# A change to a kernel

A Trainium2 kernel in raw Bass. Each change is traced through the code before it is run; then its result is given, and at the end why.

## The kernel

This version passes the check below. Parts that the changes do not touch are left out, as marked.

~~~python
import concourse.bass as bass
from concourse import mybir
from contextlib import ExitStack
P = 128
G = 16
GE = G * P
SLOTS = 3
QUAD = 4
QUADS = G // QUAD
NT = 125
BANK = 512
BIG = 1e30
C_IN = 128
HID = 64
ROW1 = HID + 2
HEADS = 8
HD = C_IN // HEADS
FF = 512
EPS_LN = 1e-5
EPS_SM = 1e-16
# ... lines 21 to 42 left out
def build(nc, t, out):
# ... lines 44 to 46 left out
    ds = bass.ds
    N = t["x"].shape[0]
# ... lines 49 to 51 left out
    NW = N + P
    assert NG >= 2 * SLOTS
    _, CONST = constants()
# ... lines 55 to 71 left out
    def dram(name, shape, dt=fp32):
        return nc.dram_tensor(name, shape, dt, kind="Internal").ap()
    def sbuf(ctx, name, shape, dt=fp32):
        return ctx.enter_context(nc.sbuf_tensor(f"{name}_{ctx.number}", list(shape), dt))
    def psum(ctx, name, shape):
        return ctx.enter_context(nc.psum_tensor(f"{name}_{ctx.number}", list(shape), fp32))
    def sem(ctx, name):
        ctx.semaphores.append(nc.alloc_semaphore(f"{name}_{ctx.number}"))
        return ctx.semaphores[-1]
    def wait(eng, semaphore, value):
        if not isinstance(value, int) or value > 0:
            eng.wait_ge(semaphore, value)
    def wait_apart(eng, semaphore, value, past):
        if not isinstance(value, int):
            value = eng.to_reg(value)
        eng.wait_ge(*past)
        wait(eng, semaphore, value)
    def spread(ap, *dims):
        return bass.AP(ap.tensor, ap.offset, [list(ap.ap[0]), *[list(d) for d in dims]])
    def over_partitions(ap, n):
        return bass.AP(ap.tensor, ap.offset, [[0, n], *[list(d) for d in ap.ap]])
# ... lines 93 to 111 left out
        def turn(self, i):
            self.i, self.at = i, 0
# ... lines 114 to 123 left out
        def link(self, instruction, apart=False):
            self.note(instruction)
            self.settle(apart)
# ... lines 127 to 137 left out
    x1 = dram("x1", (N, C_IN))
    x2 = dram("x2", (N, C_IN))
    x3 = dram("x3", (N, C_IN))
    h1_T = dram("h1_T", (C_IN, N))
    q_rows = dram("q_rows", (NW, C_IN))
    kv_rows = dram("kv_rows", (N, 2 * C_IN))
# ... lines 144 to 146 left out
    PIECES = 2
    BLOCK = -(-N // (PIECES * G))
# ... lines 149 to 151 left out
    acc = sbuf(whole, "acc", [P, 2, NW])
# ... lines 153 to 155 left out
    ident, iota, ones = const("ident"), const("iota"), const("ones")
    def turns_of(S):
        assert N % (NT * S) == 0
        return N // (NT * S)
    def halves_of(S):
        return range(0, (S + 1) // 2), range((S + 1) // 2, S)
    def parts_loop(eng, turns, part):
        def turn(i):
            part((i, 0), None if isinstance(i, int) and i == 0 else (i - 1, 1))
            part((i, 1), (i, 0))
# ... lines 166 to 171 left out
    def parts_ahead_loop(eng, turns, part):
        def turn(i):
            last = isinstance(i, int) and i == turns - 1
            part((i, 1), (i, 0), None if isinstance(i, int) and i == 0 else (i - 1, 1))
            part(None if last else (i + 1, 0), (i, 1), (i, 0))
# ... lines 177 to 183 left out
    def node_rows(table, b):
        return table[ds(b * NT, NT), :]
    class Norm:
# ... lines 187 to 191 left out
        def statistics(self, chain, x):
            chain.link(nc.vector.bn_stats(self.stats[:], x), apart=True)
            return nc.vector.bn_aggr(self.mean_var[:], self.stats[:])
        def root(self, eps):
            return nc.scalar.activation(self.std[:], self.mean_var[:, 1:2], ACT.Sqrt, bias=eps)
        def scale(self, chain, y, x):
            chain.link(nc.vector.reciprocal(self.rstd[:], self.std[:]))
            return nc.vector.tensor_scalar(y, x, self.mean_var[:, 0:1], self.rstd[:], ALU.subtract, ALU.mult)
# ... lines 200 to 205 left out
    WIDE = 4
    TURN = WIDE * NT
    assert N % TURN == 0
    def turn_rows(table, i):
        return table[i * TURN:(i + 1) * TURN, :].rearrange("(p s) c -> p s c", s=WIDE)
    def of_tile(columns, s):
        return columns[:, s:TURN:WIDE]
    def prepare_and_first():
        TURNS = N // TURN
        TILES = NCH // P
        GROUPS = [range(a, min(a + WIDE, TILES)) for a in range(0, TILES, WIDE)]
# ... lines 217 to 220 left out
        with Phase() as ctx:
            W = dict(w=sbuf(ctx, "w", [C_IN, HID]), w_T=sbuf(ctx, "w_T", [HID, C_IN]), a=sbuf(ctx, "a", [HID, 2]),
                     to_dst=sbuf(ctx, "to_dst", [C_IN, P]), to_src=sbuf(ctx, "to_src", [C_IN, HID + 1]))
            eps = sbuf(ctx, "eps", [NT, 1])
# ... lines 225 to 230 left out
            h_T = [sbuf(ctx, f"h_T{n}", [C_IN, TURN]) for n in range(2)]
# ... lines 232 to 242 left out
            turned = [psum(ctx, f"turned{n}", [P, BANK]) for n in range(2)]
# ... lines 244 to 248 left out
            consts_in, weights_in, pads_set = (sem(ctx, n) for n in ("consts_in", "weights_in", "pads_set"))
            w_turned, w_T_copied, wa_ready, weights_ready = (
                sem(ctx, n) for n in ("w_turned", "w_T_copied", "wa_ready", "weights_ready"))
            x_in = [sem(ctx, f"x_in{n}") for n in range(3)]
            rows_stored = [sem(ctx, f"rows_stored{n}") for n in range(2)]
            stats_ready, var_ready, std_ready, rstd_ready, y_ready, h_T_turned, h_T_ready, products, rows_ready = (
# ... lines 255 to 257 left out
            steps, group_ready, unit_turned, unit_ready, edges_stored, rest_stored = (
                sem(ctx, n) for n in ("steps", "group_ready", "unit_turned", "unit_ready", "edges_stored", "rest_stored"))
# ... lines 260 to 264 left out
            with nc.Block() as block:
                @block.sync
                def _(sp):
# ... lines 268 to 271 left out
                    def load_x(i):
                        sp.dma_start(x[i % 3][:], turn_rows(t["x"], i)).then_inc(x_in[i % 3], 16)
# ... lines 274 to 276 left out
                        def load(to, ap):
                            loads_of[n] += 16
                            sp.dma_start(to, ap).then_inc(edges_in[n], 16)
# ... lines 280 to 320 left out
                def _(dve):
# ... lines 322 to 328 left out
                    def statistics(i):
# ... lines 330 to 337 left out
                    def scale(i):
# ... lines 339 to 347 left out
                    def link(instruction):
                        done[0] += 1
                        instruction.then_inc(steps, 1)
                        dve.wait_ge(steps, done[0])
# ... lines 352 to 367 left out
                    def unit_out(u):
                        n, part = UNITS[u]
                        a, b = GROUPS[n].start * P, GROUPS[n].stop * P
                        to = (idx_out, *loc_out)[part][:, a:b]
# ... lines 372 to 391 left out
                def _(act):
                    def root(i):
                        act.wait_ge(var_ready, i + 1)
                        nc.scalar.activation(std[i % 2][:], mean_var[i % 2][:, :, 1], ACT.Sqrt, bias=eps[:]).then_inc(std_ready, 1)
                    def relu(i):
                        act.wait_ge(h_T_turned, i + 1)
                        wait(act, products, i - 1)
                        nc.scalar.activation(h_T[i % 2][:], turned[i % 2][:, 0:TURN], ACT.Relu).then_inc(h_T_ready, 1)
# ... lines 400 to 412 left out
                    def store_unit(u):
                        n, part = UNITS[u]
                        cols = slice(GROUPS[n].start * P, GROUPS[n].stop * P)
# ... lines 416 to 430 left out
                def _(pe):
# ... lines 432 to 437 left out
                    def turn_y(i):
                        pe.wait_ge(y_ready, i + 1)
                        wait(pe, h_T_ready, i - 1)
                        for s in range(WIDE):
                            last = nc.tensor.transpose(of_tile(turned[i % 2], s), y[i % 2][:, s, :], ident[0:NT, 0:NT])
                        last.then_inc(h_T_turned, 1)
# ... lines 444 to 463 left out
    def nodes_second():
        S = 5
        TURNS = turns_of(S)
        HALVES = halves_of(S)
        with Phase() as ctx:
            W = gat_weights(ctx, t["L0_gnn_W2"], t["L0_gnn_a_src2"], t["L0_gnn_a_dst2"], HID, C_IN)
            bias = sbuf(ctx, "bias", [NT, HID])
            sums = [sbuf(ctx, f"sums{s}", [ROW1, NT]) for s in range(S)]
            rden = [sbuf(ctx, f"rden{s}", [NT, 1]) for s in range(S)]
            rows = [sbuf(ctx, f"rows{s}", [NT, ROW1]) for s in range(S)]
            h_T = [sbuf(ctx, f"h_T{s}", [HID, NT]) for s in range(S)]
            bank = [psum(ctx, f"bank{s}", [P, BANK]) for s in range(S)]
            node_ps = [bank[s][0:NT, 0:ROW1] for s in range(S)]
            h_T_ps = [bank[s][0:HID, ROW1:ROW1 + NT] for s in range(S)]
            dst_ps = [bank[s][:, ROW1 + NT:ROW1 + 2 * NT] for s in range(S)]
            src_ps = [bank[s][0:NT, ROW1 + 2 * NT:ROW1 + 2 * NT + 1] for s in range(S)]
            weights_in, w_turned, w_T_copied = (sem(ctx, n) for n in ("weights_in", "w_turned", "w_T_copied"))
            wa_ready, weights_ready = (sem(ctx, n) for n in ("wa_ready", "weights_ready"))
            steps = [[sem(ctx, f"steps{n}_{half}") for half in range(2)] for n in range(2)]
            stored = [sem(ctx, f"stored{s}") for s in range(S)]
            sums_ready, node_ready, h_ready, h_T_turned, h_T_ready, products, rows_ready = (
                sem(ctx, n) for n in ("sums_ready", "node_ready", "h_ready", "h_T_turned", "h_T_ready",
                                      "products", "rows_ready"))
            with nc.Block() as block:
                @block.sync
                def _(sp):
# ... lines 490 to 493 left out
                    def turn(i):
                        for s in range(S):
                            sp.wait_ge(rows_ready, i * S + s + 1)
                            sp.wait_ge(weights_in, 64)
                            sp.dma_start(node_rows(table1, i * S + s), rows[s][:]).then_inc(stored[s], 16)
                    turns_loop(sp, TURNS, turn)
                    for s in range(S):
                        sp.wait_ge(stored[s], 16 * TURNS)
                @block.vector
                def _(dve):
# ... lines 504 to 509 left out
                    nc.vector.tensor_copy(W["to_dst"][:], spread(W["wa_ps"][:, 1:2], [0, P])).then_inc(weights_ready, 1)
                    def normalise(i, half, chain):
                        for s in HALVES[half]:
                            dve.wait_ge(node_ready, i * S + s + 1)
                            wait(dve, stored[s], i * 16)
# ... lines 515 to 520 left out
                            nc.vector.tensor_scalar(h, h, 0.0, None, ALU.max).then_inc(h_ready, 1)
                    chains = [[Chain(dve, steps[n][half]) for half in range(2)] for n in range(2)]
                    def part(first, second):
                        if first:
                            one = chains[0][first[1]]
                            one.turn(first[0])
                            normalise(*first, one)
                    parts_loop(dve, TURNS, part)
                @block.scalar
                def _(act):
                    act.wait_ge(weights_ready, 1)
                    def copy_sums(i, half):
                        for s in HALVES[half]:
                            wait(act, node_ready, i * S - S + s + 1)
                            nc.scalar.activation(sums[s][:], acc[0:ROW1, 0, ds((i * S + s) * NT, NT)], ACT.Copy).then_inc(sums_ready, 1)
                    def copy_h(i, half):
                        for s in HALVES[half]:
                            act.wait_ge(h_T_turned, i * S + s + 1)
                            nc.scalar.activation(h_T[s][:], h_T_ps[s], ACT.Copy).then_inc(h_T_ready, 1)
                    def copy_products(i, half):
                        for s in HALVES[half]:
                            act.wait_ge(products, i * S + s + 1)
                            nc.scalar.activation(acc[:, 1, ds((i * S + s) * NT, NT)], dst_ps[s], ACT.Copy)
                            nc.scalar.activation(rows[s][:, HID:HID + 1], src_ps[s], ACT.Copy).then_inc(rows_ready, 1)
                    def part(first, second):
                        if first:
                            copy_sums(*first)
                        if second:
                            copy_h(*second)
                            copy_products(*second)
                    parts_loop(act, TURNS, part)
                @block.tensor
                def _(pe):
                    pe.wait_ge(weights_in, 64)
                    nc.tensor.transpose(W["w_T_ps"][:], W["w"][:], ident[0:HID, 0:HID]).then_inc(w_turned, 1)
                    pe.wait_ge(w_T_copied, 1)
                    nc.tensor.matmul(W["wa_ps"][:], W["w_T"][:], W["a"][:], start=True, stop=True).then_inc(wa_ready, 1)
                    pe.wait_ge(weights_ready, 1)
                    def turn_sums(i, half):
                        for s in HALVES[half]:
                            pe.wait_ge(sums_ready, i * S + s + 1)
                            wait(pe, rows_ready, i * S - S + s + 1)
                            nc.tensor.transpose(node_ps[s], sums[s][:], ident[0:ROW1, 0:ROW1]).then_inc(node_ready, 1)
                    def turn_h(i, half):
                        for s in HALVES[half]:
                            wait_apart(pe, h_ready, i * S + s + 1, (weights_ready, 1))
                            nc.tensor.transpose(h_T_ps[s], rows[s][:, 0:HID], ident[0:NT, 0:NT]).then_inc(h_T_turned, 1)
                    def multiply(i, half):
                        for s in HALVES[half]:
                            pe.wait_ge(h_T_ready, i * S + s + 1)
                            nc.tensor.matmul(src_ps[s], h_T[s][:], W["to_src"][:, 0:1],
                                             start=True, stop=True)
                            nc.tensor.matmul(dst_ps[s], W["to_dst"][:], h_T[s][:], start=True, stop=True).then_inc(products, 1)
# ... lines 574 to 580 left out
                    parts_loop(pe, TURNS, part)
    def by_feature(ap):
        return ap.rearrange("(f a) -> f a", a=1)
    def head_major_to_dim_major(ap):
        return spread(ap, [1, HD], [HD, HEADS])
    def load_by_dim(load, to, ap, n):
        for d in range(HD):
            load(to[d * HEADS:(d + 1) * HEADS, :], bass.AP(ap.tensor, ap.offset + d * n, [[HD * n, HEADS], [1, n]]))
    class Rows:
        def __init__(self, ctx, name, eps):
            buffers = lambda n, *shape: [sbuf(ctx, f"{name}_{n}{m}", list(shape)) for m in range(2)]
            self.eps = eps
            self.stats = buffers("stats", NT, WIDE, 6)
            self.mean_var = buffers("mean_var", NT, WIDE, 2)
            self.std, self.rstd, self.shift = (buffers(n, NT, WIDE) for n in ("std", "rstd", "shift"))
            self.stats_ready, self.var_ready, self.std_ready, self.rstd_ready, self.shift_ready = (
                sem(ctx, f"{name}_{n}") for n in ("stats_ready", "var_ready", "std_ready", "rstd_ready", "shift_ready"))
        def statistics(self, dve, n, rows):
            for s in range(WIDE):
                last = nc.vector.bn_stats(self.stats[n % 2][:, s, :], rows[:, s, :])
            last.then_inc(self.stats_ready, 1)
            dve.wait_ge(self.stats_ready, n + 1)
            for s in range(WIDE):
                last = nc.vector.bn_aggr(self.mean_var[n % 2][:, s, :], self.stats[n % 2][:, s, :])
            last.then_inc(self.var_ready, 1)
        def root(self, act, n):
            act.wait_ge(self.var_ready, n + 1)
            nc.scalar.activation(self.std[n % 2][:], self.mean_var[n % 2][:, :, 1], ACT.Sqrt, bias=self.eps[:]).then_inc(self.std_ready, 1)
        def factors(self, dve, n, shift=True):
            dve.wait_ge(self.std_ready, n + 1)
            nc.vector.reciprocal(self.rstd[n % 2][:], self.std[n % 2][:]).then_inc(self.rstd_ready, 1)
            dve.wait_ge(self.rstd_ready, n + 1)
            if shift:
                nc.vector.scalar_tensor_tensor(self.shift[n % 2][:], self.mean_var[n % 2][:, :, 0], -1.0, self.rstd[n % 2][:],
                                               ALU.mult, ALU.mult).then_inc(self.shift_ready, 1)
        def act_scale(self, act, n, to, rows, kind=ACT.Identity):
            act.wait_ge(self.shift_ready, n + 1)
            for s in range(WIDE):
                last = nc.scalar.activation(to[:, s, :], rows[:, s, :], kind,
# ... lines 620 to 630 stand in the diff
            b_qkv = sbuf(ctx, "b_qkv", [NT, QKV])
# ... lines 632 to 794 stand in the diff
        def __init__(self, ctx, heads, begun):
            self.heads, self.rows, self.begun = heads, heads * G, begun
            H, R = self.heads, self.rows
            self.start = [sbuf(ctx, f"start{n}", [R, P]) for n in range(SLOTS)]
            self.end = [sbuf(ctx, f"end{n}", [R, P]) for n in range(SLOTS)]
            self.one = [sbuf(ctx, f"one{n}", [H, G]) for n in range(SLOTS)]
            self.score = sbuf(ctx, "score", [P, R])
            self.run_max = sbuf(ctx, "run_max", [R, P])
            self.shift = sbuf(ctx, "shift", [R, P])
            self.last = sbuf(ctx, "last", [R, G])
            self.over_chunks = [sbuf(ctx, f"over_chunks{n}", [H, G + 1]) for n in range(SLOTS)]
            self.before = sbuf(ctx, "before", [R, 1])
            self.before_all = sbuf(ctx, "before_all", [R, G])
            self.expo = sbuf(ctx, "expo", [R, P + 1])
            self.exps = sbuf(ctx, "exps", [R, P + 1])
            self.scales = sbuf(ctx, "scales", [R, G])
            self.rescale = [sbuf(ctx, f"rescale{n}", [P, G]) for n in range(SLOTS)]
            self.turned = psum(ctx, "turned", [R, P])
            self.small = psum(ctx, "small", [P, 3 * G + R])
            if heads == 1:
                self.pick_chunk, self.pick_head = const("ident", R, G), const("ones", R, 1)
                self.pick_row, self.pick_feature = const("ones", 1, R), const("ones", R, P)
            else:
                self.pick_chunk, self.pick_head = const("chunk_of_row"), const("head_of_row")
                self.pick_row, self.pick_feature = const("row_of_head", H), const("feature_of_row")
            names = ("score_ready", "turned_ready", "last_ready", "by_head", "running", "by_row",
                     "shifted", "exps_ready", "scales_ready", "by_edge", "weights_ready")
            (self.score_ready, self.turned_ready, self.last_ready, self.by_head, self.running,
             self.by_row, self.shifted, self.exps_ready, self.scales_ready, self.by_edge,
             self.weights_ready) = (sem(ctx, n) for n in names)
            self.structure_in = [sem(ctx, f"structure_in{n}") for n in range(SLOTS)]
            self.LOADS = 3
        def load(self, sp, g, slot):
# ... lines 828 to 830 left out
            rows = chunk_starts(g) if H == 1 else seg_start[ds(g * G, G), :, :].rearrange("c h e -> (c h) e")
            sp.dma_start(self.start[slot][:], rows).then_inc(mine, 16)
            sp.dma_start(self.end[slot][:, 0:P - 1], rows[:, 1:P]).then_inc(mine, 16)
            sp.dma_start(self.one[slot][:], over_partitions(one_seg[ds(g * G, G)], H)).then_inc(mine, 16)
# ... lines 835 to 838 left out
        def dve_last(self, dve, chain, g, slot):
            dve.wait_ge(self.structure_in[slot], (uses(g, slot) + 1) * (16 * self.LOADS))
            dve.wait_ge(self.turned_ready, g + 1)
            chain.link(nc.vector.tensor_tensor_scan(self.run_max[:], self.start[slot][:], self.turned[:], -BIG, ALU.add, ALU.max))
            nc.vector.tensor_scalar(self.last[:], self.pick_chunk, self.run_max[:, P - 1:P], None, ALU.mult).then_inc(self.last_ready, 1)
        def dve_running(self, dve, chain, g, slot):
# ... lines 845 to 848 left out
            nc.vector.tensor_tensor_scan(now[:, 1:G + 1], self.one[slot][:], self.small[0:H, 0:G], before[:, G:G + 1], ALU.add, ALU.max).then_inc(self.running, 1)
        def dve_before(self, dve, chain, g):
            dve.wait_ge(self.by_row, g + 1)
            chain.note(nc.vector.tensor_tensor(self.before_all[:], self.small[0:self.rows, G:2 * G], self.pick_chunk, ALU.mult))
        def dve_pick_before(self, chain):
            chain.settle()
            chain.note(nc.vector.tensor_reduce(self.before[:], self.before_all[:], axis=AX.X, op=ALU.add))
        def dve_maxima(self, chain, slot):
            chain.settle()
            chain.note(nc.vector.tensor_tensor_scan(self.run_max[:], self.start[slot][:], self.turned[:], self.before[:], ALU.add, ALU.max))
        def dve_shifts(self, chain, slot):
            back = lambda ap: spread(ap[:, P - 1:P], [-1, P])
            chain.settle()
            chain.note(nc.vector.tensor_tensor_scan(back(self.shift), back(self.end[slot]), back(self.run_max), -BIG, ALU.add, ALU.max))
# ... lines 863 to 872 left out
        def dve_scales(self, dve, g):
            dve.wait_ge(self.exps_ready, g + 1)
            nc.vector.tensor_scalar(self.scales[:], self.pick_chunk, self.exps[:, P:P + 1], None, ALU.mult).then_inc(self.scales_ready, 1)
        def pe_turn(self, pe, g):
            pe.wait_ge(self.begun, 1)
            pe.wait_ge(self.score_ready, g + 1)
            nc.tensor.transpose(self.turned[:], self.score[:], ident).then_inc(self.turned_ready, 1)
# ... lines 880 to 928 left out
        _, values = nc.values_load_multi_w_load_instructions(
            base[0:1, ds(c, n)], engines=engines, min_val=0, max_val=N,
            skip_runtime_bounds_check_because="a dst, or N for padding")
        return values
    def edges_gat(first):
        with Phase() as ctx:
# ... lines 935 to 952 left out
            first, steps = sem(ctx, "first"), sem(ctx, "steps")
            distance, hot_ready, summed, added = (sem(ctx, n) for n in ("distance", "hot_ready", "summed", "added"))
            AFTER = {1: "score", 3: "last", 5: "running", 7: "shift", 11: "scales", 14: "weights"}
            with nc.Block() as block:
# ... lines 957 to 976 left out
                def _(pool):
                    pool_gathers_in_line(pool, idx_in, summed, G, table1, idx, rows)
                @block.vector
                def _(dve):
# ... lines 981 to 1002 left out
                    def add(g, slot, k, at):
# ... lines 1004 to 1052 left out
                def _(act):
                    act.wait_ge(fixed_in, 48)
                    def one_hot(g, slot, j):
# ... lines 1056 to 1062 left out
                        for n in range(QUAD):
                            k = j * QUAD + n
                            last = nc.scalar.activation(hot[j % 2][:, n, :], hot[j % 2][:, n, :], ACT.Relu,
                                                        bias=weight[slot][:, k:k + 1], scale=minus[slot][:, k:k + 1])
# ... lines 1067 to 1099 left out
    def edges_transformer():
        with Phase() as ctx:
# ... lines 1102 to 1118 left out
            steps, distance, hot_ready, hot_T_turned, hot_T_ready, q_expanded, multiplied = (
                sem(ctx, n) for n in ("steps", "distance", "hot_ready", "hot_T_turned", "hot_T_ready",
                                      "q_expanded", "multiplied"))
# ... lines 1122 to 1126 left out
            with nc.Block() as block:
# ... lines 1128 to 1157 left out
                def _(pool):
                    pool_gathers(pool, begun, idx_in, summed, G, kv_rows, idx, rows, parts=QUADS)
                @block.vector
                def _(dve):
# ... lines 1162 to 1180 left out
                    def add(g, slot, j, n, at):
# ... lines 1182 to 1340 left out
        TURNS = N // TURN
# ... lines 1342 to 1370 left out
            den_ready, rden_ready = sem(ctx, "den_ready"), sem(ctx, "rden_ready")
            h_in, x_in, x_stored = ([sem(ctx, f"{n}{m}") for m in range(3)] for n in ("h_in", "x_in", "x_stored"))
            h_stored, z_stored = ([sem(ctx, f"{n}{m}") for m in range(2)] for n in ("h_stored", "z_stored"))
# ... lines 1374 to 1400 left out
                    def load_x(n):
                        sp.dma_start(x[n % 3][:], turn_rows(x1, n)).then_inc(x_in[n % 3], 16)
# ... lines 1403 to 1445 left out
                    def shift_x(n):
                        pool.wait_ge(x_in[n % 3], 16 * (n // 3 + 1))
                        nc.gpsimd.tensor_tensor(x[n % 3][:], x[n % 3][:], over_tiles(shift2), ALU.add).then_inc(x_shifted, 1)
# ... lines 1449 to 1575 left out
                    def project(n):
                        pe.wait_ge(conv_ready, n + 1)
                        pe.wait_ge(h_in[n % 3], 16 * (n // 3 + 1))
                        wait(pe, r_ready, n)
                        nc.tensor.matmul(r_T_ps, w_out[:], conv[n % 2][:], start=True, stop=False)
                        nc.tensor.matmul(r_T_ps, w_res[:], h_T[n % 3][:], start=False, stop=True).then_inc(projected, 1)
# ... lines 1582 to 1614 left out
                    def turn_y(n):
                        pe.wait_ge(y_ready, n + 1)
                        pe.wait_ge(out2_ready, min(n + 3, TURNS))
                        to_columns(back_ps, y[n % 2]).then_inc(y_turned, 1)
# ... lines 1619 to 1696 left out
                def _(pool):
                    pool_gathers_in_line(pool, idx_in, messages, QUADS, zs_rows, idx, rows)
# ... lines 1699 to 1772 left out
        S = 5
        TURNS = turns_of(S)
        HALVES = halves_of(S)
# ... lines 1776 to 1791 left out
            weights_in, eps_set = (sem(ctx, n) for n in ("weights_in", "eps_set"))
# ... lines 1793 to 1811 left out
                    def load_x(b, s):
                        sp.dma_start(x[s][:], node_rows(x2, b)).then_inc(x_in[s], 16)
# ... lines 1814 to 1832 left out
                    def part(first, second):
                        if first:
                            next_z(*first)
                        if second:
                            store(*second)
# ... lines 1838 to 1858 left out
                    def scale(i, half, chain):
                        for s in HALVES[half]:
                            dve.wait_ge(std_ready, i * S + s + 1)
                            norm[s].scale(chain, h[s][:], xn[s][:]).then_inc(y_ready, 1)
# ... lines 1863 to 1884 left out
                    def root(i, half):
                        for s in HALVES[half]:
                            act.wait_ge(var_ready, i * S + s + 1)
                            norm[s].root(eps[:]).then_inc(std_ready, 1)
                    def relu(i, half):
                        for s in HALVES[half]:
                            act.wait_ge(y_ready, i * S + s + 1)
                            nc.scalar.activation(h[s][:], h[s][:], ACT.Relu).then_inc(h_ready, 1)
# ... lines 1893 to 1940 left out
                def _(sp):
                    sp.dma_start(idx[:], src_idx).then_inc(idx_in, 16)
                    sp.dma_start(base[:], win_base.rearrange("(a c) -> a c", a=1)).then_inc(fixed_in, 16)
                    groups_loop(sp, lambda g, slot: load_edges(sp, g, slot, local, dst_local, local_in, hot_ready))
                @block.gpsimd
                def _(pool):
                    pool_gathers_in_line(pool, idx_in, summed, G, h3_rows, idx, rows)
# ... lines 1948 to 1988 left out
        S = 5
        TURNS = turns_of(S)
        HALVES = halves_of(S)
# ... lines 1992 to 1999 left out
            x_in, stored = ([sem(ctx, f"{n}{s}") for s in range(S)] for n in ("x_in", "stored"))
            sums_ready, turned, out_ready = (sem(ctx, n) for n in ("sums_ready", "turned", "out_ready"))
# ... lines 2002 to 2004 left out
                    def load_x(b, s):
                        sp.dma_start(x[s][:], node_rows(x3, b)).then_inc(x_in[s], 16)
# ... lines 2007 to 2035 left out
                    def part(first, second):
                        if second:
                            result(*second)
# ... lines 2039 to 2047 left out
                    def part(first, second):
                        if first:
                            copy_sums(*first)
# ... lines 2051 to 2059 left out
                    def part(first, second):
                        if first:
                            turn_sums(*first)
# ... lines 2063 to 2089 left out
~~~

## The check

Each version is built for the chip and then run in the instruction-level simulator with its race detector on. The run must end, and the outputs must be finite and agree with the reference within bounds. A version can fail by a data race, a semaphore race, a deadlock, NaN or inf, wrong values, a read of memory that it has not written, or a refusal by the build. The simulator fills memory that was never written with NaN and refuses most reads of bytes that still belong to an earlier tile. The race detector takes semaphore waits and drains, with what follows from them, as order. Queue order serves between TensorE's matmuls and transposes, except in the row-tile case below; on another engine it does not order a compute instruction's write after an earlier compute instruction's read, whatever the distance. It also counts as data races, when nothing orders them, two engines on one PSUM bank and 32-partition quadrant, reads included; two matmuls from different row tiles of one tiling mode into one bank and quadrant; and two Pool instructions in which different Q7 cores both read or both write the same 16 partitions, the cores being counted from each operand's start partition. A wait on an engine's compute instruction covers its earlier compute instructions. Most reads of SBUF or PSUM bytes last written under another tensor's name are refused, padding included.

## Change 1, to the kernel above

~~~diff
--- before.py
+++ after.py
@@ -620,11 +620,9 @@
                                             bias=self.shift[n % 2][:, s:s + 1], scale=self.rstd[n % 2][:, s:s + 1])
             return last
     def nodes_third():
-        S = 4
-        TURNS = turns_of(S)
-        HALVES = halves_of(S)
+        TURNS = N // TURN
+        QKV = 3 * C_IN
         with Phase() as ctx:
-            QKV = 3 * C_IN
             w_gat = sbuf(ctx, "w_gat", [ROW1, C_IN + 1])
             bias = sbuf(ctx, "bias", [NT, C_IN])
             w_qkv = sbuf(ctx, "w_qkv", [C_IN, QKV])
@@ -632,163 +630,180 @@
             w_v_raw = sbuf(ctx, "w_v_raw", [C_IN, C_IN])
             b_v_raw = sbuf(ctx, "b_v_raw", [NT, C_IN])
             eps = sbuf(ctx, "eps", [NT, 1])
-            sums = [sbuf(ctx, f"sums{s}", [ROW1, NT]) for s in range(S)]
-            rden = [sbuf(ctx, f"rden{s}", [NT, 1]) for s in range(S)]
-            x = [sbuf(ctx, f"x{s}", [NT, C_IN]) for s in range(S)]
-            xn = [sbuf(ctx, f"xn{s}", [NT, C_IN]) for s in range(S)]
-            norm = [Norm(ctx, "norm", s) for s in range(S)]
-            h = [sbuf(ctx, f"h{s}", [NT, C_IN]) for s in range(S)]
-            h_T = [sbuf(ctx, f"h_T{s}", [C_IN, NT]) for s in range(S)]
-            qkv = [sbuf(ctx, f"qkv{s}", [NT, QKV]) for s in range(S)]
-            bank = [psum(ctx, f"bank{s}", [P, BANK]) for s in range(S)]
-            conv_ps = [bank[s][0:NT, 0:C_IN + 1] for s in range(S)]
-            h_T_ps = [bank[s][:, C_IN + 1:C_IN + 1 + NT] for s in range(S)]
-            qkv_ps = [psum(ctx, f"qkv_ps{s}", [NT, QKV]) for s in range(S)]
-            weights_in, weights_ready = (sem(ctx, n) for n in ("weights_in", "weights_ready"))
-            steps = [[sem(ctx, f"steps{n}_{half}") for half in range(2)] for n in range(2)]
-            x_in = [sem(ctx, f"x_in{s}") for s in range(S)]
-            stored = [sem(ctx, f"stored{s}") for s in range(S)]
-            x_stored = [sem(ctx, f"x_stored{s}") for s in range(S)]
-            sums_ready, conv_ready, var_ready, std_ready, y_ready, h_T_turned, h_T_ready, projected, qkv_ready = (
-                sem(ctx, n) for n in ("sums_ready", "conv_ready", "var_ready", "std_ready", "y_ready",
-                                      "h_T_turned", "h_T_ready", "projected", "qkv_ready"))
-            LOADS, STORES = 8, 3
+            buffers = lambda name, n, *shape: [sbuf(ctx, f"{name}{m}", list(shape)) for m in range(n)]
+            rden = buffers("rden", 2, NT, WIDE)
+            x, xn = (buffers(n, 3, NT, WIDE, C_IN) for n in ("x", "xn"))
+            y, q = (buffers(n, 2, NT, WIDE, C_IN) for n in ("y", "q"))
+            kv = buffers("kv", 2, NT, WIDE, 2 * C_IN)
+            h_T = buffers("h_T", 2, C_IN, TURN)
+            norm = Rows(ctx, "norm", eps)
+            conv_ps = psum(ctx, "conv_ps", [P, 2, BANK])
+            h_T_ps = psum(ctx, "h_T_ps", [P, BANK])
+            q_ps = psum(ctx, "q_ps", [P, WIDE, C_IN])
+            kv_ps = [psum(ctx, f"kv_ps{m}", [P, 2, 2 * C_IN]) for m in range(2)]
+            CONV = C_IN + 1
+            conv = [conv_ps[0:NT, s // 2, s % 2 * CONV:(s % 2 + 1) * CONV] for s in range(WIDE)]
+            dens = spread(conv_ps[0:NT, 0, C_IN:CONV], [BANK, 2], [CONV, 2])
+            weights_in, gat_in, gat_set, gat_ready, weights_ready = (
+                sem(ctx, n) for n in ("weights_in", "gat_in", "gat_set", "gat_ready", "weights_ready"))
+            x_in, x_stored = ([sem(ctx, f"{n}{m}") for m in range(3)] for n in ("x_in", "x_stored"))
+            h_stored, q_stored, kv_stored = ([sem(ctx, f"{n}{m}") for m in range(2)] for n in ("h_stored", "q_stored", "kv_stored"))
+            (convolved, den_ready, rden_ready, x_shifted, xn_ready, y_ready, turned, h_ready, q_projected, kv_projected, q_copied, q_ready,
+             kv_ready) = (sem(ctx, n) for n in ("convolved", "den_ready", "rden_ready", "x_shifted", "xn_ready", "y_ready",
+                                                "turned", "h_ready", "q_projected", "kv_projected", "q_copied", "q_ready", "kv_ready"))
+            LOADS = 6
+            cols = lambda n: slice(n * TURN, (n + 1) * TURN)
+            there = lambda n: 0 <= n < TURNS
             with nc.Block() as block:
                 @block.sync
                 def _(sp):
-                    load = lambda to, ap: sp.dma_start(to, ap, allow_slow_non_contiguous=True).then_inc(weights_in, 16)
-                    sp.wait_ge(weights_ready, 1)
-                    load(w_gat[0:HID, 0:C_IN], t["L0_gnn_W2"])
-                    load(bias[:], over_partitions(t["L0_gnn_b2"], NT))
+                    def load_x(n):
+                        sp.dma_start(x[n % 3][:], turn_rows(t["x"], n)).then_inc(x_in[n % 3], 16)
+                    sp.wait_ge(gat_set, 1)
+                    sp.dma_start(w_gat[0:HID, 0:C_IN], t["L0_gnn_W2"]).then_inc(gat_in, 16)
+                    sp.dma_start(bias[:], over_partitions(t["L0_gnn_b2"], NT)).then_inc(gat_in, 16)
+                    load_x(0)
+                    load = lambda to, ap: sp.dma_start(to, ap).then_inc(weights_in, 16)
                     load(w_qkv[:, 0:C_IN], t["L1_gnn_Wq"])
                     load(w_qkv[:, C_IN:2 * C_IN], t["L1_gnn_Wk"])
                     load(w_v_raw[:], t["L1_gnn_Wv"])
+                    load_x(1)
                     load(b_qkv[:, 0:C_IN], over_partitions(t["L1_gnn_bq"], NT))
                     load(b_qkv[:, C_IN:2 * C_IN], over_partitions(t["L1_gnn_bk"], NT))
                     load(b_v_raw[:], over_partitions(t["L1_gnn_bv"], NT))
-                    load_x = lambda b, s: sp.dma_start(x[s][:], node_rows(t["x"], b)).then_inc(x_in[s], 16)
-                    for s in range(S):
-                        load_x(s, s)
-                    def store_x(i, half):
-                        for s in HALVES[half]:
-                            b = i * S + s
-                            wait_apart(sp, var_ready, b + 1, (weights_ready, 1))
-                            sp.dma_start(node_rows(x1, b), xn[s][:]).then_inc(x_stored[s], 16)
-                            if not (isinstance(i, int) and i == TURNS - 1):
-                                load_x(b + S, s)
-                    def store_projections(i, half):
-                        for s in HALVES[half]:
-                            wait_apart(sp, h_T_ready, i * S + s + 1, (weights_ready, 1))
-                            sp.dma_start(h1_T[:, ds((i * S + s) * NT, NT)], h_T[s][:]).then_inc(stored[s], 16)
-                        for s in HALVES[half]:
-                            b = i * S + s
-                            wait_apart(sp, qkv_ready, b + 1, (weights_ready, 1))
-                            sp.dma_start(node_rows(q_rows, b), qkv[s][:, 0:C_IN]).then_inc(stored[s], 16)
-                            sp.dma_start(node_rows(kv_rows, b), qkv[s][:, C_IN:QKV]).then_inc(stored[s], 16)
-                    def part(first, second):
-                        if first:
-                            store_x(*first)
-                        if second:
-                            store_projections(*second)
-                    parts_loop(sp, TURNS, part)
-                    for s in range(S):
-                        sp.wait_ge(stored[s], 16 * STORES * TURNS)
-                        sp.wait_ge(x_stored[s], 16 * TURNS)
+                    load_x(2)
+                    for k in range(-1, TURNS + 1):
+                        if there(k + 1):
+                            sp.wait_ge(xn_ready, k + 2)
+                            sp.dma_start(turn_rows(x1, k + 1), xn[(k + 1) % 3][:]).then_inc(x_stored[(k + 1) % 3], 16)
+                            if there(k + 4):
+                                load_x(k + 4)
+                        if there(k - 1):
+                            sp.wait_ge(h_ready, k)
+                            sp.dma_start(h1_T[:, cols(k - 1)], h_T[(k - 1) % 2][:]).then_inc(h_stored[(k - 1) % 2], 16)
+                            sp.wait_ge(kv_ready, 2 * k)
+                            sp.dma_start(turn_rows(kv_rows, k - 1), kv[(k - 1) % 2][:]).then_inc(kv_stored[(k - 1) % 2], 16)
+                            sp.wait_ge(q_ready, k)
+                            sp.dma_start(turn_rows(q_rows[0:N, :], k - 1), q[(k - 1) % 2][:]).then_inc(q_stored[(k - 1) % 2], 16)
+                    for m in range(3):
+                        sp.wait_ge(x_stored[m], 16 * len(range(m, TURNS, 3)))
+                    for m in range(2):
+                        for stored in (h_stored, q_stored, kv_stored):
+                            sp.wait_ge(stored[m], 16 * len(range(m, TURNS, 2)))
+                @block.gpsimd
+                def _(pool):
+                    over_tiles = lambda row: spread(row, [0, WIDE], [1, C_IN])
+                    def shift_x(n):
+                        pool.wait_ge(x_in[n % 3], 16 * (n // 3 + 1))
+                        nc.gpsimd.tensor_tensor(x[n % 3][:], x[n % 3][:], over_tiles(bias[:]), ALU.add).then_inc(x_shifted, 1)
+                    def add_bias(n):
+                        pool.wait_ge(q_copied, n + 1)
+                        nc.gpsimd.tensor_tensor(q[n % 2][:], q[n % 2][:], over_tiles(b_qkv[:, 0:C_IN]), ALU.add).then_inc(q_ready, 1)
+                    pool.wait_ge(gat_in, 32)
+                    shift_x(0)
+                    shift_x(1)
+                    pool.wait_ge(weights_ready, 1)
+                    for n in range(TURNS):
+                        if n + 2 < TURNS:
+                            shift_x(n + 2)
+                        add_bias(n)
                 @block.vector
                 def _(dve):
                     nc.vector.memset(eps[:], EPS_LN)
-                    nc.vector.memset(w_gat[:], 0.0).then_inc(weights_ready, 1)
-                    dve.wait_ge(weights_ready, 1)
-                    nc.vector.tensor_copy(w_gat[:, C_IN:C_IN + 1], ident[0:ROW1, ROW1 - 1:ROW1])
-                    dve.wait_ge(weights_in, 16 * LOADS)
-                    nc.vector.tensor_scalar(w_qkv[:, 0:C_IN], w_qkv[:, 0:C_IN], HD ** -0.5, None, ALU.mult)
-                    nc.vector.tensor_scalar(b_qkv[:, 0:C_IN], b_qkv[:, 0:C_IN], HD ** -0.5, None, ALU.mult)
-                    dims = lambda ap: ap.rearrange("p (d h) -> p d h", h=HEADS)
-                    nc.vector.tensor_copy(dims(w_qkv[:, 2 * C_IN:QKV]), head_major_to_dim_major(w_v_raw[:]))
-                    nc.vector.tensor_copy(dims(b_qkv[:, 2 * C_IN:QKV]), head_major_to_dim_major(b_v_raw[:])).then_inc(weights_ready, 1)
-                    dve.wait_ge(weights_ready, 2)
-                    def new_x(i, half, chain):
-                        for s in HALVES[half]:
-                            dve.wait_ge(conv_ready, i * S + s + 1)
-                            wait(dve, x_stored[s], i * 16)
-                            chain.link(nc.vector.tensor_scalar(rden[s][:], conv_ps[s][:, C_IN:C_IN + 1], EPS_SM, None, ALU.add))
-                            chain.link(nc.vector.reciprocal(rden[s][:], rden[s][:]))
-                            last = nc.vector.scalar_tensor_tensor(xn[s][:], conv_ps[s][:, 0:C_IN], rden[s][:],
-                                                                  bias[:], ALU.mult, ALU.add)
-                            chain.link(last)
-                            dve.wait_ge(x_in[s], i * 16 + 16)
-                            chain.link(nc.vector.tensor_tensor(xn[s][:], xn[s][:], x[s][:], ALU.add))
-                            norm[s].statistics(chain, xn[s][:]).then_inc(var_ready, 1)
-                    def scale(i, half, chain):
-                        for s in HALVES[half]:
-                            dve.wait_ge(std_ready, i * S + s + 1)
-                            norm[s].scale(chain, h[s][:], xn[s][:]).then_inc(y_ready, 1)
-                    def add_bias(i, half):
-                        for s in HALVES[half]:
-                            dve.wait_ge(projected, i * S + s + 1)
-                            wait(dve, stored[s], i * (16 * STORES))
-                            nc.vector.tensor_tensor(qkv[s][:], qkv_ps[s][:], b_qkv[:], ALU.add).then_inc(qkv_ready, 1)
-                    chains = [[Chain(dve, steps[n][half], (weights_ready, 2)) for half in range(2)] for n in range(2)]
-                    def part(first, second):
-                        if second:
-                            two = chains[1][second[1]]
-                            two.turn(second[0])
-                            scale(*second, two)
-                        if first:
-                            one = chains[0][first[1]]
-                            one.turn(first[0])
-                            new_x(*first, one)
-                        if second:
-                            add_bias(*second)
-                    parts_loop(dve, TURNS, part)
+                    nc.vector.memset(w_gat[:], 0.0).then_inc(gat_set, 1)
+                    dve.wait_ge(gat_set, 1)
+                    nc.vector.tensor_copy(w_gat[:, C_IN:C_IN + 1], ident[0:ROW1, ROW1 - 1:ROW1]).then_inc(gat_ready, 1)
+                    def new_x(n):
+                        dve.wait_ge(convolved, n + 1)
+                        nc.vector.tensor_scalar(rden[n % 2][:], dens, EPS_SM, None, ALU.add).then_inc(den_ready, 1)
+                        dve.wait_ge(den_ready, n + 1)
+                        nc.vector.reciprocal(rden[n % 2][:], rden[n % 2][:]).then_inc(rden_ready, 1)
+                        dve.wait_ge(rden_ready, n + 1)
+                        dve.wait_ge(x_shifted, n + 1)
+                        wait(dve, x_stored[n % 3], 16 * (n // 3))
+                        wait(dve, y_ready, n - 2)
+                        for s in range(WIDE):
+                            last = nc.vector.scalar_tensor_tensor(xn[n % 3][:, s, :], conv[s][:, 0:C_IN], rden[n % 2][:, s:s + 1],
+                                                                  x[n % 3][:, s, :], ALU.mult, ALU.add)
+                        last.then_inc(xn_ready, 1)
+                        dve.wait_ge(xn_ready, n + 1)
+                        norm.statistics(dve, n, xn[n % 3])
+                    def add_bias(n):
+                        wait(dve, kv_stored[n % 2], 16 * (n // 2))
+                        for m in range(2):
+                            dve.wait_ge(kv_projected, 2 * n + m + 1)
+                            nc.vector.tensor_tensor(kv[n % 2][:, 2 * m:2 * m + 2, :], kv_ps[m][0:NT, :, :],
+                                                    spread(b_qkv[:, C_IN:QKV], [0, 2], [1, 2 * C_IN]), ALU.add).then_inc(kv_ready, 1)
+                    for k in range(-1, TURNS + 1):
+                        if there(k + 1):
+                            new_x(k + 1)
+                            norm.factors(dve, k + 1)
+                        if k == 0:
+                            dve.wait_ge(weights_in, 16 * LOADS)
+                            nc.vector.tensor_scalar(w_qkv[:, 0:C_IN], w_qkv[:, 0:C_IN], HD ** -0.5, None, ALU.mult)
+                            nc.vector.tensor_scalar(b_qkv[:, 0:C_IN], b_qkv[:, 0:C_IN], HD ** -0.5, None, ALU.mult)
+                            dims = lambda ap: ap.rearrange("p (d h) -> p d h", h=HEADS)
+                            nc.vector.tensor_copy(dims(w_qkv[:, 2 * C_IN:QKV]), head_major_to_dim_major(w_v_raw[:]))
+                            nc.vector.tensor_copy(dims(b_qkv[:, 2 * C_IN:QKV]), head_major_to_dim_major(b_v_raw[:])).then_inc(weights_ready, 1)
+                            dve.wait_ge(weights_ready, 1)
+                        if there(k - 1):
+                            add_bias(k - 1)
                 @block.scalar
                 def _(act):
-                    act.wait_ge(weights_ready, 2)
-                    def copy_sums(i, half):
-                        for s in HALVES[half]:
-                            wait(act, conv_ready, i * S - S + s + 1)
-                            nc.scalar.activation(sums[s][:], acc[0:ROW1, 0, ds((i * S + s) * NT, NT)], ACT.Copy).then_inc(sums_ready, 1)
-                    def root(i, half):
-                        for s in HALVES[half]:
-                            act.wait_ge(var_ready, i * S + s + 1)
-                            norm[s].root(eps[:]).then_inc(std_ready, 1)
-                    def relu(i, half):
-                        for s in HALVES[half]:
-                            act.wait_ge(h_T_turned, i * S + s + 1)
-                            wait(act, stored[s], i * (16 * STORES))
-                            nc.scalar.activation(h_T[s][:], h_T_ps[s], ACT.Relu).then_inc(h_T_ready, 1)
-                    def part(first, second):
-                        if first:
-                            copy_sums(*first)
-                        if second:
-                            relu(*second)
-                        if first:
-                            root(*first)
-                    parts_loop(act, TURNS, part)
+                    def copy_q(n):
+                        wait(act, q_stored[n % 2], 16 * (n // 2))
+                        act.wait_ge(q_projected, n + 1)
+                        nc.scalar.activation(q[n % 2][:], q_ps[0:NT, :, :], ACT.Copy).then_inc(q_copied, 1)
+                    def copy_h(n):
+                        act.wait_ge(turned, n + 1)
+                        wait(act, q_projected, n - 1)
+                        wait(act, h_stored[n % 2], 16 * (n // 2))
+                        nc.scalar.activation(h_T[n % 2][:], h_T_ps[:, 0:TURN], ACT.Copy).then_inc(h_ready, 1)
+                    for k in range(-1, TURNS + 1):
+                        if there(k - 1):
+                            copy_q(k - 1)
+                        if there(k + 1):
+                            norm.root(act, k + 1)
+                        if there(k):
+                            copy_h(k)
+                        if there(k + 1):
+                            wait(act, turned, k)
+                            norm.act_scale(act, k + 1, y[(k + 1) % 2], xn[(k + 1) % 3], ACT.Relu).then_inc(y_ready, 1)
                 @block.tensor
                 def _(pe):
-                    pe.wait_ge(weights_ready, 2)
-                    def convolve(i, half):
-                        for s in HALVES[half]:
-                            pe.wait_ge(sums_ready, i * S + s + 1)
-                            wait(pe, var_ready, i * S - S + s + 1)
-                            nc.tensor.matmul(conv_ps[s], sums[s][:], w_gat[:], start=True, stop=True).then_inc(conv_ready, 1)
-                    def turn_y(i, half):
-                        for s in HALVES[half]:
-                            pe.wait_ge(y_ready, i * S + s + 1)
-                            nc.tensor.transpose(h_T_ps[s], h[s][:], ident[0:NT, 0:NT]).then_inc(h_T_turned, 1)
-                    def project(i, half):
-                        for s in HALVES[half]:
-                            pe.wait_ge(h_T_ready, i * S + s + 1)
-                            wait(pe, qkv_ready, i * S - S + s + 1)
-                            nc.tensor.matmul(qkv_ps[s][:], h_T[s][:], w_qkv[:], start=True, stop=True).then_inc(projected, 1)
-                    def part(first, second):
-                        if first:
-                            convolve(*first)
-                        if second:
-                            turn_y(*second)
-                            project(*second)
-                    parts_loop(pe, TURNS, part)
+                    pe.wait_ge(gat_ready, 1)
+                    pe.wait_ge(gat_in, 32)
+                    def convolve(n):
+                        wait(pe, xn_ready, n)
+                        for s in range(WIDE):
+                            last = nc.tensor.matmul(conv[s], of_tile(acc[0:ROW1, 0, cols(n)], s), w_gat[:], start=True, stop=True)
+                        last.then_inc(convolved, 1)
+                    def project(n):
+                        pe.wait_ge(h_ready, n + 1)
+                        for m in range(2):
+                            wait(pe, kv_ready, 2 * (n - 1) + m + 1)
+                            for s in range(2):
+                                last = nc.tensor.matmul(kv_ps[m][0:NT, s, :], of_tile(h_T[n % 2], 2 * m + s), w_qkv[:, C_IN:QKV], start=True, stop=True)
+                            last.then_inc(kv_projected, 1)
+                        wait(pe, q_copied, n)
+                        for s in range(WIDE):
+                            last = nc.tensor.matmul(q_ps[0:NT, s, :], of_tile(h_T[n % 2], s), w_qkv[:, 0:C_IN], start=True, stop=True)
+                        last.then_inc(q_projected, 1)
+                    def turn_y(n):
+                        pe.wait_ge(y_ready, n + 1)
+                        wait(pe, h_ready, n)
+                        for s in range(WIDE):
+                            last = nc.tensor.transpose(of_tile(h_T_ps, s), y[n % 2][:, s, :], ident[0:NT, 0:NT])
+                        last.then_inc(turned, 1)
+                    for k in range(-1, TURNS + 1):
+                        if there(k + 1):
+                            convolve(k + 1)
+                        if k == 1:
+                            pe.wait_ge(weights_ready, 1)
+                        if there(k - 1):
+                            project(k - 1)
+                        if there(k):
+                            turn_y(k)
     def chunk_starts(g):
         return start_row[ds(g * GE, GE)].rearrange("(c e) -> c e", e=P)
     class Softmax:
~~~

### Trace

1. The diff, in order.
- Header: `S = 4`, `HALVES` and the unrolled/looped turns go; `TURNS = N // TURN` with TURN 500 and WIDE 4; `QKV` moves up.
- Buffers: `sums` and `h` go. New are `rden`, `x`/`xn` (3 slots), `y`/`q`/`kv`/`h_T` (2 slots), `Rows` for the norm, and PSUM `conv_ps`, `h_T_ps`, `q_ps`, `kv_ps[2]`, with the view `dens`.
- Semaphores: thirteen progress ones, five for set-up, store and load ones per slot; `LOADS = 6`.
- SP: new load order and a loop k = -1..TURNS.
- Pool: `shift_x` and `add_bias` for q.
- DVE: `new_x`, `factors`, weights at k = 0, `add_bias` for kv.
- ACT: `copy_q`, `root`, `copy_h`, `act_scale` with Relu.
- PE: `convolve` straight from `acc`, `project`, `turn_y`.

2. PSUM space. `conv_ps` is 2×512 fp32, two banks; `h_T_ps` one; `q_ps` 4×128 = 512, one; each `kv_ps` 2×256 = 512, one. Six banks of eight. conv[1] takes columns 129..257 of bank 0, conv[3] the same of bank 1, so no matmul crosses a bank. Each matmul is a whole group with `start=True`, so the bit clearing the Trainium skill's PSUM page describes harms no open sum.

3. Is `dens` the right four words? The start is column 128, with steps 512 and 129: 128, 257, 640, 769. Those are column 128 of conv[0], conv[1], conv[2], conv[3], in order s. All steps remain in the partition. The output `rden[n % 2][:]` is [125, 4] while the input is [125, 2, 2]: equal element counts, different dims. No printed line shows a builder rule about that, so a small risk remains.

4. SBUF. x and xn take 6×2048 B, y and q 4×2048, kv 2×4096, h_T 2×2000, weights about 5 KiB: near 37 KiB, about 20 KiB above the old phase. `acc` depends on N, which is not printed, so no total can be formed.

5. Row layout. `turn_rows` puts row 500i + 4p + s at partition p, tile s. `of_tile(acc[0:ROW1, 0, cols(n)], s)` takes columns s, s+4, ..., 125 of them, so product row p is node 4p + s. `turn_y` writes column 4p + s of `h_T_ps`, natural order, which `h1_T[:, cols(k - 1)]` stores unchanged. `project` takes columns s::4 again into `q_ps[0:NT, s, :]`, and kv tile 2m+s lands in `kv[:, 2m+s]`. Values agree: x + bias, then conv·rden added; Relu moves ahead of the transpose, harmless elementwise.

6. Set-up. `memset(w_gat)` increments `gat_set`; SP and DVE both wait 1; the DMA writes rows 0..63, columns 0..127, the copy writes column 128, disjoint. PE waits `gat_ready` 1 and `gat_in` 32; Pool waits 32 for `bias`. The `weights_in` loads number wq, wk, wv, bq, bk, bv = 6, and DVE waits 96. The V columns of `w_qkv` and `b_qkv` come from DVE copies, then `weights_ready` 1; PE waits at k = 1 before `project(0)`, Pool waits before `add_bias(0)`. `eps` is set before bn work, and `root` waits `var_ready`, which covers it.

7. Deadlock, first trips. PE k=-1: convolve(0). DVE k=-1: `convolved` 1, `x_shifted` 1 (Pool runs shift_x(0), shift_x(1) before `weights_ready`), then statistics and `std_ready` 1 from ACT root(0). ACT gives `y_ready` 1. k=0: convolve(1) needs `xn_ready` 1; turn_y(0) needs `y_ready` 1; copy_h(0) needs `turned` 1; DVE new_x(1), then weights. k=1: Pool shift_x(2) is free after `weights_ready`; x[2] was loaded up front. DVE factors(2) needs root(2), behind copy_q(0), behind project(0), whose `h_ready` 1 is from k=0. No cycle.

8. A middle trip, k=10. DVE factors(11) needs root(11), behind copy_q(9), behind project(9): `h_ready` 10 (ACT k=9), `kv_ready` 17 and 18 (DVE add_bias(8), k=9), `q_copied` 9 (k=9). Pool shift_x(11) follows add_bias(8), whose copy is ACT k=9. x load 11 is SP k=7, needing `xn_ready` 9. Last trip k=TURNS: only project, copy_q, add_bias and the stores of TURNS-1 run. SP's final waits count `len(range(m, TURNS, 3))` and `len(range(m, TURNS, 2))`, matching the stores.

9. Is `xn[n % 3]` overwritten while ACT reads it? new_x(3) waits `y_ready` 1, act_scale(0) done, and `x_stored[0]` 16. For n=10: `y_ready` 8 covers act_scale(7), the slot's user. The slot's bn_stats read is covered by DVE's own later `xn_ready` waits. Closed.

10. `rstd`/`shift` have only two slots, yet new_x(n) waits `y_ready` n-2, covering act_scale(n-3). Could factors(n) overwrite what act_scale(n-2) reads? `factors` first waits `std_ready` n+1; root(n) sits on ACT at k=n-1, after act_scale(n-1) of k=n-2. A wait on an engine's compute instruction covers its earlier compute instructions, so this closes. `mean_var[n%2]`: root(n-2) is covered by `std_ready`, the DVE shift read of n-2 by `xn_ready` n waited in new_x(n-1). `stats` and `rden` close through the same wait. `std`: root(n) waits `var_ready` n+1, later on DVE than reciprocal(n-2).

11. PE-side buffers. `conv_ps`: convolve(n) waits `xn_ready` n, after all reads of n-1, dens included. `h_T_ps`: turn_y(n) waits `h_ready` n. `y[n%2]`: act_scale(n) waits `turned` n-1, turn_y(n-2) done. `h_T[n%2]`: copy_h(n) waits `q_projected` n-1, so project(n-2) is finished, kv part included, and `h_stored`. `kv_ps[m]`: `kv_ready` 2(n-1)+m+1 is exactly add_bias(n-1) part m. `q_ps`: `q_copied` n. No two engines meet in a bank.

12. x, q, kv. load_x(k+4) follows `xn_ready` k+2, the last read of that slot; the Pool write precedes through `x_shifted`. copy_q(n) waits `q_stored[n%2]` 16·(n//2), behind the Pool add through `q_ready`. kv the same with `kv_stored`. Each slot semaphore has one DMA in flight, because the next store needs data made after the wait on the previous one; no increments mix.

13. Operand legality. Pool touches SBUF only, always from partition 0, as its ownership of 16 partitions per core wants. `scalar_tensor_tensor` has one PSUM tensor. kv's `spread(b_qkv, [0, 2], [1, 256])` matches [125, 2, 256]. DMA last dims are contiguous, so dropping `allow_slow_non_contiguous` costs nothing. PE contractions of 66, 125 and 128 all start at partition 0.

14. Weighing: no ordering, count or layout fault was found. The riskiest access is the two-slot `rstd`/`shift` rewrite, closed by `dve.wait_ge(self.std_ready, n + 1)`. Residual doubt rests on the shape of `dens` against `rden` and on an SBUF total that cannot be formed. The forecast is a pass.

Verdict before the run: it passes the check (chance of passing: 86 in 100).

### Result

The version passed the check.

## Why change 1 passed

A near version failed with a data race:

~~~text
PsumBankConflict: PSUM bank conflict (core 0): Activation READ(qkv_ps0_6) and the earlier DVE READ(qkv_ps0_6) both use PSUM bank 3, partitions 0-31, and nothing orders them: the earlier instruction is DVE instruction #11292 and engine Activation is only synchronized with DVE instructions through #11288.
Prior Instruction I-23539 : DVE TensorTensor wait:S[projected_6]>=93 out=[dt.float32@kv1_6_set:[[1024, 125], [1, 256]]] in=[dt.float32@qkv_ps0_6_set+128:[[512, 125], [1, 256]], dt.float32@b_qkv_6_set+128:[[384, 125], [1, 256]]] op=AluOpType.add  update:S[kv_ready_6]++1
[cut]
~~~

From that version to this one (the hunks that bear on the fault; 3 others are left out):

~~~diff
--- before.py
+++ after.py
@@ -640,5 +640,6 @@
             conv_ps = psum(ctx, "conv_ps", [P, 2, BANK])
             h_T_ps = psum(ctx, "h_T_ps", [P, BANK])
-            qkv_ps = [psum(ctx, f"qkv_ps{s}", [P, BANK]) for s in range(WIDE)]
+            q_ps = psum(ctx, "q_ps", [P, WIDE, C_IN])
+            kv_ps = [psum(ctx, f"kv_ps{m}", [P, 2, 2 * C_IN]) for m in range(2)]
             CONV = C_IN + 1
             conv = [conv_ps[0:NT, s // 2, s % 2 * CONV:(s % 2 + 1) * CONV] for s in range(WIDE)]
@@ -730,7 +731,8 @@
                     def add_bias(n):
                         wait(dve, kv_stored[n % 2], 16 * (n // 2))
-                        for s in range(WIDE):
-                            dve.wait_ge(projected, WIDE * n + s + 1)
-                            nc.vector.tensor_tensor(kv[n % 2][:, s, :], qkv_ps[s][0:NT, C_IN:QKV], b_qkv[:, C_IN:QKV], ALU.add).then_inc(kv_ready, 1)
+                        for m in range(2):
+                            dve.wait_ge(kv_projected, 2 * n + m + 1)
+                            nc.vector.tensor_tensor(kv[n % 2][:, 2 * m:2 * m + 2, :], kv_ps[m][0:NT, :, :],
+                                                    spread(b_qkv[:, C_IN:QKV], [0, 2], [1, 2 * C_IN]), ALU.add).then_inc(kv_ready, 1)
                     for k in range(-1, TURNS + 1):
                         if there(k + 1):
@@ -751,10 +753,9 @@
                     def copy_q(n):
                         wait(act, q_stored[n % 2], 16 * (n // 2))
-                        for s in range(WIDE):
-                            act.wait_ge(projected, WIDE * n + s + 1)
-                            nc.scalar.activation(q[n % 2][:, s, :], qkv_ps[s][0:NT, 0:C_IN], ACT.Copy).then_inc(q_copied, 1)
+                        act.wait_ge(q_projected, n + 1)
+                        nc.scalar.activation(q[n % 2][:], q_ps[0:NT, :, :], ACT.Copy).then_inc(q_copied, 1)
                     def copy_h(n):
                         act.wait_ge(turned, n + 1)
-                        wait(act, projected, WIDE * (n - 1))
+                        wait(act, q_projected, n - 1)
                         wait(act, h_stored[n % 2], 16 * (n // 2))
                         nc.scalar.activation(h_T[n % 2][:], h_T_ps[:, 0:TURN], ACT.Copy).then_inc(h_ready, 1)
@@ -780,8 +781,13 @@
                     def project(n):
                         pe.wait_ge(h_ready, n + 1)
+                        for m in range(2):
+                            wait(pe, kv_ready, 2 * (n - 1) + m + 1)
+                            for s in range(2):
+                                last = nc.tensor.matmul(kv_ps[m][0:NT, s, :], of_tile(h_T[n % 2], 2 * m + s), w_qkv[:, C_IN:QKV], start=True, stop=True)
+                            last.then_inc(kv_projected, 1)
+                        wait(pe, q_copied, n)
                         for s in range(WIDE):
-                            wait(pe, q_copied, WIDE * (n - 1) + s + 1)
-                            wait(pe, kv_ready, WIDE * (n - 1) + s + 1)
-                            nc.tensor.matmul(qkv_ps[s][0:NT, 0:QKV], of_tile(h_T[n % 2], s), w_qkv[:], start=True, stop=True).then_inc(projected, 1)
+                            last = nc.tensor.matmul(q_ps[0:NT, s, :], of_tile(h_T[n % 2], s), w_qkv[:, 0:C_IN], start=True, stop=True)
+                        last.then_inc(q_projected, 1)
                     def turn_y(n):
                         pe.wait_ge(y_ready, n + 1)
~~~

The place most likely to break was where the projections are read out of PSUM, since two engines take parts of the same product.

In the near version each tile's q, k and v went into one `qkv_ps[s]`, a whole bank. ACT read `qkv_ps[s][0:NT, 0:C_IN]` and DVE read `qkv_ps[s][0:NT, C_IN:QKV]`. Apart from their waits on `q_stored` and `kv_stored`, both functions waited only on `projected`, which orders PE before each reader; in the turn reported, nothing ordered either reader before the other.

The message names the DVE read on `qkv_ps0_6`. Its wait, 93 = 4·23 + 0 + 1, gives n = 23, s = 0. It also names an Activation read of the same bank 3, partitions 0-31. The Activation instruction itself is cut and is likely `copy_q`.

Disjoint columns do not help. The message and the Trainium skill's PSUM page agree that two engines on one bank and quadrant collide, reads included.

This version allocates by reader. `q_ps` fills one bank (4·128 = 512 words) and only ACT reads it. Each `kv_ps[m]` fills another (2·256 = 512) and only DVE reads it.

PE's rewrites are held off by `wait(pe, q_copied, n)` and `wait(pe, kv_ready, 2 * (n - 1) + m + 1)`. The readers are held off by `q_projected` and `kv_projected`.

On a chip. No chip run of this version is shown, and a pass in the simulator leaves that open.

The trace in hindsight. The forecast was right. Step 11 decided it, with "No two engines meet in a bank". That is true, but the step argued only PE against each reader. It never set ACT's reads beside DVE's, and step 14 named `rstd`/`shift` as the riskiest access instead.

Step 4 is false in "about 20 KiB above the old phase". The large new buffers take 12288 + 8192 + 8192 + 4000 = 32672 bytes. The old ones took 2000 + 6144 + 2000 + 6144 = 16288, so growth is 16384 bytes, 16 KiB, plus a few hundred bytes at most.

The pass settles two doubts: the build accepts the [125, 2, 2] `dens` input with the [125, 4] `rden` output, and SBUF holds the phase. Step 4 had left the SBUF total open, because N is not printed.

To carry over. When a change splits the reading of a matmul's output between ScalarE and VectorE, list every reader of each PSUM bank and quadrant: disjoint columns do not separate them, so each engine needs its own bank or quadrant, or a wait between the two reads.
